# A change to a kernel

A Trainium2 kernel in raw Bass. Each change is traced through the code before it is run; then its result is given, and at the end why.

## The inputs

From the reference program:

~~~python
kernel_name = 'mk_conv_preact_d1_conv_nchw256_294fd3'
_drawn_inputs = setup_inputs
def setup_inputs(seed: int = 0):
    np.random.seed(seed)
    _w = jnp.asarray
    def _rec_inputs():
        import jax
        import jax.numpy as jnp
        _gk = jax.random.key(seed)
        x = -0.000125 + 0.9999 * jax.random.normal(jax.random.fold_in(_gk, 1), (32, 256, 64, 64), jnp.float32)
        return x
    x = _rec_inputs()
    def _L0_conv_setup():
        import jax, jax.numpy as jnp
        import numpy as np
        K = 3
        key = jax.random.key(seed)
        k1, k2 = jax.random.split(key)
        B, CIN, COUT, L = (32, 256, 256, 64)
        x = jax.random.normal(k1, (B, CIN, L, L), dtype=jnp.float32)
        rng = jnp.sqrt(jnp.asarray(1.0 / (CIN * K * K), dtype=jnp.float32))
        weight = (jax.random.uniform(k2, (COUT, CIN, K, K), dtype=jnp.float32) - 0.5) * 2.0 * rng
        return {'x': x, 'weight': weight}
    _L0_conv_all = _L0_conv_setup()
    _L0_conv_in = {k: v for k, v in _L0_conv_all.items() if k in ('weight', )}
    del _L0_conv_all
    return {
        "x": x,
        "L0_conv_weight": _L0_conv_in["weight"],
    }
def setup_inputs(seed=0):
    import zlib
    import numpy as np
    out = dict(_drawn_inputs(seed))
    spreads = {}
    factors = {}
    for name, (base, spread) in spreads.items():
        noise = np.random.default_rng([zlib.crc32(name.encode()), seed]).standard_normal(out[name].shape)
        drawn = base * np.exp(spread * noise) if base else spread * noise
        out[name] = jnp.asarray(drawn.astype(out[name].dtype))
    for name, factor in factors.items():
        out[name] = (out[name] * factor).astype(out[name].dtype)
    return out
~~~

## The kernel

This version passes the check below.

~~~python
import concourse.bass as bass
from concourse import mybir
from contextlib import ExitStack
def groupnorm_conv3x3_residual(nc: bass.Bass, x: bass.AP, weight: bass.AP, out: bass.AP):
    f32, f16, i32 = mybir.dt.float32, mybir.dt.float16, mybir.dt.int32
    ALU = mybir.AluOpType
    ACT = mybir.ActivationFunctionType
    AX = mybir.AxisListType
    IMAGES, C, H, W = x.shape
    P = 128
    CH = C // P
    GROUP = C // 32
    HALF = H // 2
    TILES = HALF // 4
    NPIX = TILES * W
    PIECE = HALF * W
    PAIRS = ((1, 2), (3, 4), (0, 5))
    KW = 3
    UCOL = KW * CH * C
    GN_EPS = 1e-5
    ROW_SCALE = 32.0
    TAP_SCALE = 2.0 ** 14
    SETS = 3
    LAST = IMAGES - 1
    x_v = x.rearrange("n (c p) (h r) w -> n h c p (r w)", p=P, h=2)
    out_v = out.rearrange("n (c p) (h r) w -> n h c p (r w)", p=P, h=2)
    w_v = weight.rearrange("(c p) i a b -> c p (i a b)", p=P)
    with ExitStack() as ctx:
        def sb(name, shape, dt):
            return ctx.enter_context(nc.sbuf_tensor(name, shape, dt))
        def sem(name):
            return ctx.enter_context(nc.semaphore(name))
        xbuf = sb("xbuf", [P, 2, 2, CH, PIECE], f32)
        xn = sb("xn", [P, HALF + 4, CH, W], f32)
        diff = sb("diff", [P, TILES, 4, CH, W], f32)
        vrow = sb("vrow", [P, TILES, 2, CH, W], f32)
        v_hi = sb("v_hi", [P, 3, TILES, 2, CH, W], f16)
        v_lo = sb("v_lo", [P, 3, TILES, 2, CH, W], f16)
        u_hi = sb("u_hi", [P, 6, UCOL], f16)
        u_lo = sb("u_lo", [P, 6, UCOL], f16)
        w_row0 = sb("w_row0", [P, UCOL], f32)
        w_row2 = sb("w_row2", [P, UCOL], f32)
        first = sb("first", [P, CH, 2, NPIX], f32)
        sumdiff = sb("sumdiff", [P, CH, TILES, 2, W], f32)
        junk = sb("junk", [P, 2, PIECE], f16)
        ident = sb("ident", [P, P], f32)
        group_avg = sb("group_avg", [P, P], f32)
        zrow = sb("zrow", [P, CH * W], f32)
        sums = sb("sums", [P, 2, CH], f32)
        negmean = sb("negmean", [P, CH], f32)
        gn = sb("gn", [P, 4, CH], f32)
        gain = sb("gain", [P, CH], f32)
        shift = sb("shift", [P, CH], f32)
        wmax = sb("wmax", [P, CH], f32)
        wpow = sb("wpow", [P, CH], f32)
        expmask = sb("expmask", [P, CH], i32)
        wrec = sb("wrec", [P, CH], f32)
        unsc = sb("unsc", [P, 4, CH], f32)
        wT = [w_row0[:, :], sumdiff[:, :, :, :, :].rearrange("p c t b w -> p (c t b w)")[:, 0:UCOL],
              w_row2[:, :]]
        wbuf = xbuf[:, 1].rearrange("p h c n -> p (h c n)")
        wraw = wbuf[:, 0:CH * C * 9].rearrange("p (c n) -> p c n", c=CH)
        mix = [wbuf[:, n * UCOL:(n + 1) * UCOL] for n in range(4)]
        prod = ctx.enter_context(nc.psum_tensor("prod", [P, SETS, 2, NPIX], f32))
        stat = ctx.enter_context(nc.psum_tensor("stat", [P, 512], f32))
        wt_banks = prod[:, :, :, :].rearrange("p s b n -> p (s b) n")
        w_loaded = [sem(f"w_loaded{c}") for c in range(CH)]
        x_loaded = [[sem(f"x_loaded{h}{c}") for c in range(CH)] for h in range(2)]
        stored = [[sem(f"stored{h}{c}") for c in range(CH)] for h in range(2)]
        const_step = sem("const_step")
        const_ready = sem("const_ready")
        wscale_step = sem("wscale_step")
        w_scaled = sem("w_scaled")
        w_turned = sem("w_turned")
        wt_ready = sem("wt_ready")
        mixed = sem("mixed")
        u_hi_ready = sem("u_hi_ready")
        u_ready = sem("u_ready")
        table_ready = sem("table_ready")
        sums_ready = sem("sums_ready")
        mean_ready = sem("mean_ready")
        negmean_ready = sem("negmean_ready")
        squares_ready = sem("squares_ready")
        var_ready = sem("var_ready")
        variance_ready = sem("variance_ready")
        root_ready = sem("root_ready")
        gn_step = sem("gn_step")
        gain_made = sem("gain_made")
        gain_ready = sem("gain_ready")
        norm_ready = sem("norm_ready")
        edge_copied = sem("edge_copied")
        pq_ready = sem("pq_ready")
        diff_ready = sem("diff_ready")
        vrow_ready = sem("vrow_ready")
        v_hi_ready = sem("v_hi_ready")
        v_ready = sem("v_ready")
        products_done = sem("products_done")
        first_ready = sem("first_ready")
        set_read = sem("set_read")
        rows_added = sem("rows_added")
        fours_added = sem("fours_added")
        def wait_all(eng, *needs):
            needs = [(s, n) for s, n in needs if not isinstance(n, int) or n > 0]
            for s, n in needs:
                if not isinstance(n, int):
                    eng.lower_val(n)
            for s, n in needs:
                eng.wait_ge(s, n)
        block = ctx.enter_context(nc.Block())
        @block.sync
        def _(sp):
            def load(i, par, h, c):
                sp.dma_start(xbuf[:, par, h, c, :], x_v[i, h, c]).then_inc(x_loaded[h][c], 16)
            def image(i, par, more):
                for h in range(2):
                    for c in range(CH):
                        sp.wait_ge(set_read, 12 * i + 6 * h + 4 + c + 1)
                        sp.dma_start(out_v[i, h, c], xbuf[:, par, h, c, :]).then_inc(stored[h][c], 16)
                    for c in range(CH if more else 0):
                        wait_all(sp, (stored[h][c], 16 * i + 16), (x_loaded[h][c], 16 * i + 32))
                        load(i + 2, par, h, c)
            for c in range(CH):
                sp.dma_start(wraw[:, c, :], w_v[c]).then_inc(w_loaded[c], 16)
            for c in range(CH):
                for h in range(2):
                    load(0, 0, h, c)
            sp.wait_ge(u_ready, 6)
            for h in range(2):
                for c in range(CH):
                    sp.wait_ge(x_loaded[h][c], 16)
                    load(1, 1, h, c)
            with sp.Fori(0, IMAGES // 2 - 1) as two:
                image(2 * two, 0, True)
                image(2 * two + 1, 1, True)
            image(LAST - 1, 0, False)
            image(LAST, 1, False)
            for h in range(2):
                for c in range(CH):
                    sp.wait_ge(stored[h][c], 16 * IMAGES)
        @block.gpsimd
        def _(pool):
            pool.memset(ident[:, :], 0.0).then_inc(const_step, 1)
            pool.memset(group_avg[:, :], 1.0 / (GROUP * H * W)).then_inc(const_step, 1)
            pool.memset(zrow[:, :], 0.0)
            pool.wait_ge(const_step, 2)
            pool.affine_select(out=ident[:, :], in_=ident[:, :], compare_op=ALU.not_equal, fill=1.0,
                               base=0, pattern=[[-1, P]], channel_multiplier=1).then_inc(const_step, 1)
            groups = group_avg[:, :].rearrange("p (g m) -> p g m", m=GROUP)
            pool.affine_select(out=groups, in_=groups, compare_op=ALU.is_ge, fill=0.0, base=0,
                               pattern=[[-GROUP, P // GROUP], [0, GROUP]],
                               channel_multiplier=1).then_inc(const_step, 1)
            pool.wait_ge(const_step, 4)
            pool.affine_select(out=groups, in_=groups, compare_op=ALU.is_ge, fill=0.0, base=GROUP - 1,
                               pattern=[[GROUP, P // GROUP], [0, GROUP]],
                               channel_multiplier=-1).then_inc(const_ready, 1)
        @block.scalar
        def _(act):
            def add_up(i, par):
                for c in range(CH):
                    wait_all(act, (x_loaded[0][c], 16 * (i + 1)), (x_loaded[1][c], 16 * (i + 1)),
                             (sums_ready, CH * i + c) if c else (squares_ready, CH * i))
                    nc.scalar.activation(junk[:, :, :], xbuf[:, par, :, c, :], ACT.Copy,
                                         accum_out=sums[:, 0, c:c + 1]).then_inc(sums_ready, 1)
            def square_up(i, par, c):
                wait_all(act, (squares_ready, CH * i + c) if c else (negmean_ready, i + 1))
                nc.scalar.activation(junk[:, :, :], xbuf[:, par, :, c, :], ACT.Square,
                                     bias=negmean[:, c:c + 1],
                                     accum_out=sums[:, 1, c:c + 1]).then_inc(squares_ready, 1)
            def root_up(i):
                act.wait_ge(variance_ready, i + 1)
                nc.scalar.activation(gn[:, 1, :], gn[:, 0, :], ACT.Sqrt).then_inc(root_ready, 1)
            def normalise(i, par, h):
                wait_all(act, (diff_ready, 2 * i + h), (gain_ready, i + 1 if h == 0 else 0))
                edge, other = (0, HALF + 1) if h == 0 else (HALF + 1, 0)
                flat = xn[:, :, :, :].rearrange("p r c w -> p r (c w)")
                if h == 1:
                    nc.scalar.activation(flat[:, other, :], flat[:, HALF, :],
                                         ACT.Copy).then_inc(edge_copied, 1)
                    act.wait_ge(edge_copied, i + 1)
                nc.scalar.activation(flat[:, edge, :], zrow[:, :], ACT.Copy)
                for c in range(CH):
                    rows = xbuf[:, par, h, c, :].rearrange("p (r w) -> p r w", w=W)
                    ins = nc.scalar.activation(xn[:, 1:HALF + 1, c, :], rows, ACT.Identity,
                                               bias=shift[:, c:c + 1], scale=gain[:, c:c + 1])
                    if h == 0:
                        ins = nc.scalar.activation(xn[:, other, c, :], xbuf[:, par, 1, c, 0:W],
                                                   ACT.Identity, bias=shift[:, c:c + 1],
                                                   scale=gain[:, c:c + 1])
                ins.then_inc(norm_ready, 1)
            def high_part(g, k):
                wait_all(act, (vrow_ready, g + 1), (products_done, 2 * g - 4))
                nc.scalar.activation(v_hi[:, k].rearrange("p t j c w -> p (t j c w)"),
                                     vrow[:, :, :, :, :].rearrange("p t j c w -> p (t j c w)"),
                                     ACT.Copy).then_inc(v_hi_ready, 1)
            def copy_first(u, k, c):
                q = 6 * u + 2 * k + c
                if k == 2:
                    return
                bank = prod[:, q_set(k, c), 0, :]
                wait_all(act, (products_done, q + 1), (set_read, q - 3 if k == 0 else q - 1))
                ins = nc.scalar.activation(first[:, c, 0, :], bank, ACT.Copy, scale=unsc[:, 0, c:c + 1])
                if k == 1:
                    ins = nc.scalar.activation(first[:, c, 1, :], bank, ACT.Copy,
                                               scale=unsc[:, 1, c:c + 1])
                ins.then_inc(first_ready, 1)
            def high_weights(n, j, src, factor):
                if n < 4:
                    act.wait_ge(mixed, (2, 3, 5, 6)[n])
                nc.scalar.activation(u_hi[:, j, :], src, ACT.Copy, scale=factor).then_inc(u_hi_ready, 1)
            def image(i, par, last=False):
                for s in range(6):
                    u, k, g = 2 * i + s // 3, s % 3, 6 * i + s
                    copy_first(u, k, 0)
                    if s == 3 and not last:
                        square_up(i + 1, 1 - par, 1)
                    copy_first(u, k, 1)
                    if not (last and s >= 4):
                        high_part(g + 2, (k + 2) % 3)
                    if s == 0:
                        normalise(i, par, 1)
                    if not last:
                        if s == 1:
                            add_up(i + 1, 1 - par)
                        if s == 2:
                            square_up(i + 1, 1 - par, 0)
                        if s == 3:
                            root_up(i + 1)
                            normalise(i + 1, 1 - par, 0)
            act.wait_ge(const_ready, 1)
            nc.scalar.activation(junk[:, 0, 0:1], zrow[:, 0:1], ACT.Sqrt).then_inc(table_ready, 1)
            act.wait_ge(table_ready, 1)
            add_up(0, 0)
            square_up(0, 0, 0)
            square_up(0, 0, 1)
            high_weights(0, 1, mix[1], -1.0 / 6)
            root_up(0)
            normalise(0, 0, 0)
            high_weights(1, 2, mix[2], -1.0 / 6)
            high_part(0, 0)
            high_weights(2, 3, mix[0], 1.0 / 24)
            high_weights(3, 4, mix[3], 1.0 / 24)
            high_part(1, 1)
            high_weights(4, 0, wT[0], 0.25)
            high_weights(5, 5, wT[2], 1.0)
            image(0, 0)
            with act.Fori(0, IMAGES // 2 - 1) as two:
                image(2 * two + 1, 1)
                image(2 * two + 2, 0)
            image(LAST, 1, last=True)
        @block.tensor
        def _(pe):
            def product_set(i, s, c, wait_weights=False):
                q = 12 * i + 2 * s + c
                k = s % 3
                if wait_weights:
                    pe.wait_ge(u_ready, 2 * (k + 1))
                wait_all(pe, (v_ready, 6 * i + s + 1 if c == 0 else 0), (set_read, q - SETS + 1))
                for b, j in enumerate(PAIRS[k]):
                    bank = prod[:, q_set(k, c), b, :].rearrange("p (t w) -> p t w", w=W)
                    n = 0
                    for kw in (1, 0, 2):
                        o0, o1 = max(0, 1 - kw), W - max(0, kw - 1)
                        for ci in range(CH):
                            col = (kw * CH + ci) * C + c * P
                            for u, v in ((u_hi, v_hi), (u_hi, v_lo), (u_lo, v_hi)):
                                ins = nc.tensor.matmul(bank[:, :, o0:o1], u[:, j, col:col + P],
                                                       v[:, k, :, b, ci, o0 + kw - 1:o1 + kw - 1],
                                                       start=(n == 0), stop=(n == 3 * KW * CH - 1))
                                n += 1
                ins.then_inc(products_done, 1)
            def group_mean(i):
                wait_all(pe, (sums_ready, CH * (i + 1)), (gain_ready, i))
                nc.tensor.matmul(stat[:, 0:CH], group_avg[:, :], sums[:, 0, :], start=True,
                                 stop=True).then_inc(mean_ready, 1)
            def group_var(i):
                pe.wait_ge(squares_ready, CH * (i + 1))
                nc.tensor.matmul(stat[:, CH:2 * CH], group_avg[:, :], sums[:, 1, :], start=True,
                                 stop=True).then_inc(var_ready, 1)
            def image(i, last=False, first=False):
                for s in range(6):
                    for c in range(CH):
                        product_set(i, s, c, wait_weights=first and s < 3 and c == 0)
                    if s == 2 and not last:
                        group_mean(i + 1)
                    if s == 3 and not last:
                        group_var(i + 1)
            pe.wait_ge(const_ready, 1)
            for tap in range(9):
                if tap >= 6:
                    pe.wait_ge(wt_ready, tap - 5)
                for c in range(CH):
                    if tap == 0:
                        pe.wait_ge(w_scaled, c + 1)
                    for ci in range(CH):
                        src = wraw[:, c, :].rearrange("p (i t) -> p i t", t=9)[:, ci * P:ci * P + P, tap]
                        ins = nc.tensor.transpose(
                            wt_banks[:, tap % 6, ci * C + c * P:ci * C + c * P + P], src, ident[:, :])
                ins.then_inc(w_turned, 1)
            group_mean(0)
            group_var(0)
            pe.wait_ge(wt_ready, 9)
            image(0, first=True)
            with pe.Fori(1, LAST) as i:
                image(i)
            image(LAST, last=True)
        @block.vector
        def _(dve):
            def centre(i):
                dve.wait_ge(mean_ready, i + 1)
                nc.vector.tensor_scalar(negmean[:, :], stat[:, 0:CH], -1.0, None,
                                        ALU.mult).then_inc(negmean_ready, 1)
            GN_STEPS = 4
            def variance(i):
                wait_all(dve, (var_ready, i + 1), (norm_ready, 2 * i))
                nc.vector.tensor_scalar(gn[:, 0, :], stat[:, CH:2 * CH], GN_EPS, None,
                                        ALU.add).then_inc(variance_ready, 1)
            def make_gain(i):
                step = GN_STEPS * i
                var, root, y, t = (gn[:, n, :] for n in range(4))
                dve.wait_ge(root_ready, i + 1)
                nc.vector.reciprocal(y, root).then_inc(gn_step, 1)
                dve.wait_ge(gn_step, step + 1)
                nc.vector.tensor_tensor(t, var, y, ALU.mult).then_inc(gn_step, 1)
                dve.wait_ge(gn_step, step + 2)
                nc.vector.tensor_tensor(root, t, y, ALU.mult).then_inc(gn_step, 1)
                dve.wait_ge(gn_step, step + 3)
                nc.vector.tensor_scalar(t, root, -0.5 * ROW_SCALE, 1.5 * ROW_SCALE, ALU.mult,
                                        ALU.add).then_inc(gn_step, 1)
                dve.wait_ge(gn_step, step + 4)
                nc.vector.tensor_tensor(gain[:, :], t, y, ALU.mult).then_inc(gain_made, 1)
                dve.wait_ge(gain_made, i + 1)
                nc.vector.tensor_tensor(shift[:, :], negmean[:, :], gain[:, :],
                                        ALU.mult).then_inc(gain_ready, 1)
            def transform(u, k):
                flat = xn[:, :, :, :].rearrange("p r c w -> p (r c w)")
                R = CH * W
                def rows(a, n):
                    return flat[:, a * R:(a + 4 * TILES) * R].rearrange(
                        "p (t m) -> p t m", t=TILES)[:, :, 0:n * R]
                def dif(a, n):
                    return diff[:, :, a:a + n, :, :].rearrange("p t r c w -> p t (r c w)")
                def vset(a, n):
                    return vrow[:, :, a:a + n, :, :].rearrange("p t j c w -> p t (j c w)")
                g = 3 * u + k
                if k == 0:
                    wait_all(dve, (norm_ready, u + 1), (vrow_ready, g))
                    nc.vector.scalar_tensor_tensor(dif(0, 2), rows(1, 2), -4.0, rows(3, 2), ALU.mult,
                                                   ALU.add).then_inc(pq_ready, 1)
                    wait_all(dve, (pq_ready, u + 1), (v_ready, g))
                    nc.vector.tensor_tensor(vset(0, 1), dif(1, 1), dif(0, 1), ALU.add)
                    nc.vector.tensor_tensor(vset(1, 1), dif(1, 1), dif(0, 1),
                                            ALU.subtract).then_inc(vrow_ready, 1)
                if k == 1:
                    dve.wait_ge(vrow_ready, g)
                    nc.vector.tensor_tensor(
                        diff[:, :, :, :, :].rearrange("p t r c w -> p (t r c w)"),
                        flat[:, 2 * R:(HALF + 2) * R], flat[:, 0:HALF * R],
                        ALU.subtract).then_inc(diff_ready, 1)
                    wait_all(dve, (diff_ready, u + 1), (v_ready, g))
                    nc.vector.scalar_tensor_tensor(vset(0, 1), dif(1, 1), 2.0, dif(2, 1), ALU.mult,
                                                   ALU.add)
                    nc.vector.scalar_tensor_tensor(vset(1, 1), dif(1, 1), -2.0, dif(2, 1), ALU.mult,
                                                   ALU.add).then_inc(vrow_ready, 1)
                if k == 2:
                    dve.wait_ge(v_ready, g)
                    nc.vector.scalar_tensor_tensor(vset(0, 2), dif(0, 2), -4.0, dif(2, 2), ALU.mult,
                                                   ALU.add).then_inc(vrow_ready, 1)
            def low_part(g, k):
                dve.wait_ge(v_hi_ready, g + 1)
                hi, lo = (v[:, k].rearrange("p t j c w -> p (t j c w)") for v in (v_hi, v_lo))
                nc.vector.tensor_tensor(lo, vrow[:, :, :, :, :].rearrange("p t j c w -> p (t j c w)"),
                                        hi, ALU.subtract).then_inc(v_ready, 1)
            def gather(u, par, h, k, c):
                q = 6 * u + 2 * k + c
                xr = xbuf[:, par, h, c, :].rearrange("p (t r w) -> p t r w", r=4, w=W)
                x2 = xbuf[:, par, h, c, :].rearrange("p (t s m) -> p t s m", s=2, m=2 * W)
                m = [prod[:, q_set(k, c), b, :].rearrange("p (t w) -> p t w", w=W) for b in range(2)]
                f = [first[:, c, b, :].rearrange("p (t w) -> p t w", w=W) for b in range(2)]
                sd = sumdiff[:, c, :, :, :].rearrange("p t b w -> p t (b w)")
                pos, neg, neg2 = (unsc[:, n, c:c + 1] for n in (0, 2, 3))
                if k < 2:
                    wait_all(dve, (first_ready, 4 * u + 2 * k + c + 1),
                             (fours_added, 2 * u + c - 1) if k == 0 else (rows_added, 2 * u + c + 1))
                    nc.vector.scalar_tensor_tensor(sumdiff[:, c, :, 0, :], m[1], pos, f[0], ALU.mult,
                                                   ALU.add)
                    nc.vector.scalar_tensor_tensor(sumdiff[:, c, :, 1, :], m[1], neg if k == 0 else neg2,
                                                   f[k], ALU.mult, ALU.add).then_inc(set_read, 1)
                if k == 0:
                    dve.wait_ge(set_read, q + 1)
                    both = sd.unsqueeze(2).broadcast_to([P, TILES, 2, 2 * W])
                    nc.vector.tensor_tensor(x2, x2, both, ALU.add).then_inc(rows_added, 1)
                if k == 1:
                    dve.wait_ge(set_read, q + 1)
                    nc.vector.tensor_tensor(x2[:, :, 0, :], x2[:, :, 0, :], sd, ALU.add)
                    nc.vector.scalar_tensor_tensor(x2[:, :, 1, :], sd, 4.0, x2[:, :, 1, :], ALU.mult,
                                                   ALU.add).then_inc(fours_added, 1)
                if k == 2:
                    wait_all(dve, (products_done, q + 1), (fours_added, 2 * u + c + 1))
                    nc.vector.scalar_tensor_tensor(xr[:, :, 0, :], m[0], pos, xr[:, :, 0, :], ALU.mult,
                                                   ALU.add)
                    nc.vector.scalar_tensor_tensor(xr[:, :, 3, :], m[1], pos, xr[:, :, 3, :], ALU.mult,
                                                   ALU.add).then_inc(set_read, 1)
            def image(i, par, last=False):
                for s in range(6):
                    u, h, k, g = 2 * i + s // 3, s // 3, s % 3, 6 * i + s
                    if s == 3 and not last:
                        centre(i + 1)
                    gather(u, par, h, k, 0)
                    ahead = not (last and s >= 4)
                    if ahead:
                        transform(2 * i + (s + 2) // 3, (k + 2) % 3)
                    gather(u, par, h, k, 1)
                    if s == 3 and not last:
                        variance(i + 1)
                    if ahead:
                        low_part(g + 2, (k + 2) % 3)
                    if s == 3 and not last:
                        make_gain(i + 1)
            nc.vector.memset(expmask[:, :], 0x7F800000).then_inc(wscale_step, 1)
            for c in range(CH):
                dve.wait_ge(w_loaded[c], 16)
                nc.vector.tensor_reduce(wmax[:, c:c + 1], wraw[:, c, :], AX.X, ALU.max,
                                        apply_absolute_value=True).then_inc(wscale_step, 1)
            dve.wait_ge(wscale_step, 3)
            nc.vector.tensor_tensor(wpow[:, :].bitcast(i32), wmax[:, :].bitcast(i32), expmask[:, :],
                                    ALU.bitwise_and).then_inc(wscale_step, 1)
            dve.wait_ge(wscale_step, 4)
            nc.vector.tensor_scalar(wmax[:, :], wpow[:, :], 2.0 ** -100, None,
                                    ALU.max).then_inc(wscale_step, 1)
            dve.wait_ge(wscale_step, 5)
            nc.vector.reciprocal(wrec[:, :], wmax[:, :]).then_inc(wscale_step, 1)
            for n, sign in enumerate((1.0, 2.0, -1.0, -2.0)):
                nc.vector.tensor_scalar(unsc[:, n, :], wmax[:, :], sign / (TAP_SCALE * ROW_SCALE), None,
                                        ALU.mult).then_inc(wscale_step, 1)
            dve.wait_ge(wscale_step, 10)
            for c in range(CH):
                nc.vector.tensor_scalar(wraw[:, c, :], wraw[:, c, :], wrec[:, c:c + 1], TAP_SCALE,
                                        ALU.mult, ALU.mult).then_inc(w_scaled, 1)
            def low_weights(n, j, src, factor):
                dve.wait_ge(u_hi_ready, n + 1)
                nc.vector.scalar_tensor_tensor(u_lo[:, j, :], src, factor, u_hi[:, j, :], ALU.mult,
                                               ALU.subtract).then_inc(u_ready, 1)
            for tap in range(9):
                dve.wait_ge(w_turned, tap + 1)
                a, b = divmod(tap, KW)
                nc.vector.tensor_copy(wT[a][:, b * CH * C:(b + 1) * CH * C],
                                      wt_banks[:, tap % 6, :]).then_inc(wt_ready, 1)
            dve.wait_ge(wt_ready, 9)
            w0, w1, w2 = wT
            nc.vector.tensor_tensor(mix[0], w0, w2, ALU.add).then_inc(mixed, 1)
            centre(0)
            dve.wait_ge(mixed, 1)
            nc.vector.tensor_tensor(mix[1], mix[0], w1, ALU.add).then_inc(mixed, 1)
            nc.vector.tensor_tensor(mix[2], mix[0], w1, ALU.subtract).then_inc(mixed, 1)
            nc.vector.scalar_tensor_tensor(mix[3], w2, 4.0, w0, ALU.mult, ALU.add).then_inc(mixed, 1)
            dve.wait_ge(mixed, 4)
            nc.vector.scalar_tensor_tensor(mix[0], w1, 2.0, mix[3], ALU.mult, ALU.add).then_inc(mixed, 1)
            variance(0)
            low_weights(0, 1, mix[1], -1.0 / 6)
            make_gain(0)
            dve.wait_ge(mixed, 5)
            nc.vector.scalar_tensor_tensor(mix[3], w1, -2.0, mix[3], ALU.mult, ALU.add).then_inc(mixed, 1)
            transform(0, 0)
            low_weights(1, 2, mix[2], -1.0 / 6)
            low_part(0, 0)
            transform(0, 1)
            low_weights(2, 3, mix[0], 1.0 / 24)
            low_weights(3, 4, mix[3], 1.0 / 24)
            low_part(1, 1)
            low_weights(4, 0, w0, 0.25)
            low_weights(5, 5, w2, 1.0)
            image(0, 0)
            with dve.Fori(0, IMAGES // 2 - 1) as two:
                image(2 * two + 1, 1)
                image(2 * two + 2, 0)
            image(LAST, 1, last=True)
def q_set(k, c):
    return (2 * k + c) % 3
_INS = ['x', 'L0_conv_weight']
_OUTS = [((32, 256, 64, 64), 'float32')]
def kernel(**inputs):
    import numpy as _np
    import concourse.bacc as _bacc
    from concourse import mybir as _mybir
    from concourse.bass_utils import run_bass_kernel_spmd as _run
    nc = _bacc.Bacc("TRN2", target_bir_lowering=False, num_devices=1)
    arrays, args = {}, []
    for name in _INS:
        a = _np.ascontiguousarray(inputs[name])
        arrays[f"in_{name}_dram"] = a
        args.append(nc.dram_tensor(f"in_{name}_dram", a.shape, _mybir.dt.from_np(a.dtype), kind="ExternalInput").ap())
    for i, (shape, dtype) in enumerate(_OUTS):
        dt = _mybir.dt.from_np(_np.dtype(dtype))
        args.append(nc.dram_tensor(f"out_{i}_dram", shape, dt, kind="ExternalOutput").ap())
    groupnorm_conv3x3_residual(nc, *args)
    r = _run(nc, [arrays], core_ids=[0])
    got = tuple(r.results[0][f"out_{i}_dram"] for i in range(len(_OUTS)))
    return got[0]
~~~

## The check

Each version is built for the chip and then run in the instruction-level simulator with its race detector on. The run must end, and the outputs must be finite and agree with the reference within bounds. A version can fail by a data race, a semaphore race, a deadlock, NaN or inf, wrong values, a read of memory that it has not written, or a refusal by the build. The simulator fills memory that was never written with NaN and refuses most reads of bytes that still belong to an earlier tile.

## Change 1, to the kernel above

~~~diff
--- before.py
+++ after.py
@@ -40,7 +40,7 @@
         u_lo = sb("u_lo", [P, 6, UCOL], f16)
         w_row0 = sb("w_row0", [P, UCOL], f32)
         w_row2 = sb("w_row2", [P, UCOL], f32)
-        first = sb("first", [P, CH, 2, NPIX], f32)
+        twice = sb("twice", [P, CH, TILES, W], f32)
         sumdiff = sb("sumdiff", [P, CH, TILES, 2, W], f32)
         junk = sb("junk", [P, 2, PIECE], f16)
         ident = sb("ident", [P, P], f32)
@@ -94,9 +94,13 @@
         vrow_ready = sem("vrow_ready")
         v_hi_ready = sem("v_hi_ready")
         v_ready = sem("v_ready")
-        products_done = sem("products_done")
-        first_ready = sem("first_ready")
+        started = sem("started")
+        seeded = sem("seeded")
+        summed = sem("summed")
+        ends_done = sem("ends_done")
+        sums_copied = sem("sums_copied")
         set_read = sem("set_read")
+        diff_made = sem("diff_made")
         rows_added = sem("rows_added")
         fours_added = sem("fours_added")
         def wait_all(eng, *needs):
@@ -114,7 +118,7 @@
             def image(i, par, more):
                 for h in range(2):
                     for c in range(CH):
-                        sp.wait_ge(set_read, 12 * i + 6 * h + 4 + c + 1)
+                        sp.wait_ge(set_read, 4 * i + 2 * h + c + 1)
                         sp.dma_start(out_v[i, h, c], xbuf[:, par, h, c, :]).then_inc(stored[h][c], 16)
                     for c in range(CH if more else 0):
                         wait_all(sp, (stored[h][c], 16 * i + 16), (x_loaded[h][c], 16 * i + 32))
@@ -187,22 +191,25 @@
                                                    ACT.Identity, bias=shift[:, c:c + 1],
                                                    scale=gain[:, c:c + 1])
                 ins.then_inc(norm_ready, 1)
-            def high_part(g, k):
-                wait_all(act, (vrow_ready, g + 1), (products_done, 2 * g - 4))
+            def high_part(g, k, freed=()):
+                wait_all(act, (vrow_ready, g + 1), *freed)
                 nc.scalar.activation(v_hi[:, k].rearrange("p t j c w -> p (t j c w)"),
                                      vrow[:, :, :, :, :].rearrange("p t j c w -> p (t j c w)"),
                                      ACT.Copy).then_inc(v_hi_ready, 1)
-            def copy_first(u, k, c):
-                q = 6 * u + 2 * k + c
-                if k == 2:
-                    return
-                bank = prod[:, q_set(k, c), 0, :]
-                wait_all(act, (products_done, q + 1), (set_read, q - 3 if k == 0 else q - 1))
-                ins = nc.scalar.activation(first[:, c, 0, :], bank, ACT.Copy, scale=unsc[:, 0, c:c + 1])
-                if k == 1:
-                    ins = nc.scalar.activation(first[:, c, 1, :], bank, ACT.Copy,
-                                               scale=unsc[:, 1, c:c + 1])
-                ins.then_inc(first_ready, 1)
+            def seed(u, k, c):
+                n = 4 * u + 2 * k + c
+                a, b = (prod[:, q_set(k, c), m, :] for m in range(2))
+                wait_all(act, (started, n + 1), (diff_made, n - 1))
+                nc.scalar.activation(b, a, ACT.Copy).then_inc(seeded, 1)
+                nc.scalar.activation(twice[:, c, :, :].rearrange("p t w -> p (t w)"), a, ACT.Copy,
+                                     scale=unsc[:, 1 + k, c:c + 1])
+            def copy_sum(u, k, c):
+                n = 4 * u + 2 * k + c
+                b = prod[:, q_set(k, c), 1, :].rearrange("p (t w) -> p t w", w=W)
+                wait_all(act, (summed, n + 1), (fours_added if k == 0 else rows_added,
+                                                2 * u + c - 1 if k == 0 else 2 * u + c + 1))
+                nc.scalar.activation(sumdiff[:, c, :, 0, :], b, ACT.Copy,
+                                     scale=unsc[:, 0, c:c + 1]).then_inc(sums_copied, 1)
             def high_weights(n, j, src, factor):
                 if n < 4:
                     act.wait_ge(mixed, (2, 3, 5, 6)[n])
@@ -210,12 +217,17 @@
             def image(i, par, last=False):
                 for s in range(6):
                     u, k, g = 2 * i + s // 3, s % 3, 6 * i + s
-                    copy_first(u, k, 0)
+                    if k < 2:
+                        seed(u, k, 0)
+                        seed(u, k, 1)
                     if s == 3 and not last:
                         square_up(i + 1, 1 - par, 1)
-                    copy_first(u, k, 1)
                     if not (last and s >= 4):
-                        high_part(g + 2, (k + 2) % 3)
+                        used = (summed, 4 * u + 2 * k) if k else (ends_done, 2 * u)
+                        high_part(g + 2, (k + 2) % 3, (used,))
+                    if k < 2:
+                        copy_sum(u, k, 0)
+                        copy_sum(u, k, 1)
                     if s == 0:
                         normalise(i, par, 1)
                     if not last:
@@ -249,25 +261,48 @@
             image(LAST, 1, last=True)
         @block.tensor
         def _(pe):
-            def product_set(i, s, c, wait_weights=False):
-                q = 12 * i + 2 * s + c
-                k = s % 3
+            def product(k, b, c, fresh):
+                bank = prod[:, q_set(k, c), b, :].rearrange("p (t w) -> p t w", w=W)
+                n = 0
+                for kw in (1, 0, 2):
+                    o0, o1 = max(0, 1 - kw), W - max(0, kw - 1)
+                    for ci in range(CH):
+                        col = (kw * CH + ci) * C + c * P
+                        for u, v in ((u_hi, v_hi), (u_hi, v_lo), (u_lo, v_hi)):
+                            ins = nc.tensor.matmul(bank[:, :, o0:o1], u[:, PAIRS[k][b], col:col + P],
+                                                   v[:, k, :, b, ci, o0 + kw - 1:o1 + kw - 1],
+                                                   start=(fresh and n == 0), stop=(n == 3 * KW * CH - 1),
+                                                   skip_group_check=True)
+                            n += 1
+                return ins
+            def prime():
+                pe.wait_ge(u_ready, 2)
+                for set_ in range(SETS):
+                    nc.tensor.matmul(prod[:, set_, 1, :], u_hi[:, 1, 0:P], u_hi[:, 1, 0:NPIX], start=True,
+                                     stop=True, skip_group_check=True)
+            def pair(i, s, wait_weights=False):
+                k, u = s % 3, 2 * i + s // 3
                 if wait_weights:
                     pe.wait_ge(u_ready, 2 * (k + 1))
-                wait_all(pe, (v_ready, 6 * i + s + 1 if c == 0 else 0), (set_read, q - SETS + 1))
-                for b, j in enumerate(PAIRS[k]):
-                    bank = prod[:, q_set(k, c), b, :].rearrange("p (t w) -> p t w", w=W)
-                    n = 0
-                    for kw in (1, 0, 2):
-                        o0, o1 = max(0, 1 - kw), W - max(0, kw - 1)
-                        for ci in range(CH):
-                            col = (kw * CH + ci) * C + c * P
-                            for u, v in ((u_hi, v_hi), (u_hi, v_lo), (u_lo, v_hi)):
-                                ins = nc.tensor.matmul(bank[:, :, o0:o1], u[:, j, col:col + P],
-                                                       v[:, k, :, b, ci, o0 + kw - 1:o1 + kw - 1],
-                                                       start=(n == 0), stop=(n == 3 * KW * CH - 1))
-                                n += 1
-                ins.then_inc(products_done, 1)
+                wait_all(pe, (v_ready, 6 * i + s + 1))
+                for c in range(CH):
+                    if (k, c) in ((0, 1), (1, 0)):
+                        wait_all(pe, (set_read, 2 * u - 1 + k))
+                    else:
+                        wait_all(pe, (sums_copied, 4 * u if k == 0 else 4 * u + 1))
+                    product(k, 0, c, True).then_inc(started, 1)
+                for c in range(CH):
+                    wait_all(pe, (seeded, 4 * u + 2 * k + c + 1))
+                    product(k, 1, c, False).then_inc(summed, 1)
+            def ends(i, s, wait_weights=False):
+                u = 2 * i + s // 3
+                if wait_weights:
+                    pe.wait_ge(u_ready, 6)
+                wait_all(pe, (v_ready, 6 * i + s + 1))
+                for c in range(CH):
+                    wait_all(pe, (sums_copied, 4 * u + 2 + c))
+                    product(2, 0, c, True)
+                    product(2, 1, c, True).then_inc(ends_done, 1)
             def group_mean(i):
                 wait_all(pe, (sums_ready, CH * (i + 1)), (gain_ready, i))
                 nc.tensor.matmul(stat[:, 0:CH], group_avg[:, :], sums[:, 0, :], start=True,
@@ -278,8 +313,10 @@
                                  stop=True).then_inc(var_ready, 1)
             def image(i, last=False, first=False):
                 for s in range(6):
-                    for c in range(CH):
-                        product_set(i, s, c, wait_weights=first and s < 3 and c == 0)
+                    if s % 3 < 2:
+                        pair(i, s, wait_weights=first and s < 3)
+                    else:
+                        ends(i, s, wait_weights=first and s < 3)
                     if s == 2 and not last:
                         group_mean(i + 1)
                     if s == 3 and not last:
@@ -299,6 +336,7 @@
             group_mean(0)
             group_var(0)
             pe.wait_ge(wt_ready, 9)
+            prime()
             image(0, first=True)
             with pe.Fori(1, LAST) as i:
                 image(i)
@@ -371,31 +409,27 @@
                 nc.vector.tensor_tensor(lo, vrow[:, :, :, :, :].rearrange("p t j c w -> p (t j c w)"),
                                         hi, ALU.subtract).then_inc(v_ready, 1)
             def gather(u, par, h, k, c):
-                q = 6 * u + 2 * k + c
                 xr = xbuf[:, par, h, c, :].rearrange("p (t r w) -> p t r w", r=4, w=W)
                 x2 = xbuf[:, par, h, c, :].rearrange("p (t s m) -> p t s m", s=2, m=2 * W)
                 m = [prod[:, q_set(k, c), b, :].rearrange("p (t w) -> p t w", w=W) for b in range(2)]
-                f = [first[:, c, b, :].rearrange("p (t w) -> p t w", w=W) for b in range(2)]
                 sd = sumdiff[:, c, :, :, :].rearrange("p t b w -> p t (b w)")
-                pos, neg, neg2 = (unsc[:, n, c:c + 1] for n in (0, 2, 3))
+                n, pos = 4 * u + 2 * k + c, unsc[:, 0, c:c + 1]
                 if k < 2:
-                    wait_all(dve, (first_ready, 4 * u + 2 * k + c + 1),
-                             (fours_added, 2 * u + c - 1) if k == 0 else (rows_added, 2 * u + c + 1))
-                    nc.vector.scalar_tensor_tensor(sumdiff[:, c, :, 0, :], m[1], pos, f[0], ALU.mult,
-                                                   ALU.add)
-                    nc.vector.scalar_tensor_tensor(sumdiff[:, c, :, 1, :], m[1], neg if k == 0 else neg2,
-                                                   f[k], ALU.mult, ALU.add).then_inc(set_read, 1)
+                    dve.wait_ge(sums_copied, n + 1)
+                    nc.vector.scalar_tensor_tensor(sumdiff[:, c, :, 1, :], sumdiff[:, c, :, 0, :],
+                                                   -1.0 - k, twice[:, c, :, :], ALU.mult,
+                                                   ALU.add).then_inc(diff_made, 1)
+                    dve.wait_ge(diff_made, n + 1)
                 if k == 0:
-                    dve.wait_ge(set_read, q + 1)
                     both = sd.unsqueeze(2).broadcast_to([P, TILES, 2, 2 * W])
                     nc.vector.tensor_tensor(x2, x2, both, ALU.add).then_inc(rows_added, 1)
                 if k == 1:
-                    dve.wait_ge(set_read, q + 1)
+                    dve.wait_ge(rows_added, 2 * u + c + 1)
                     nc.vector.tensor_tensor(x2[:, :, 0, :], x2[:, :, 0, :], sd, ALU.add)
                     nc.vector.scalar_tensor_tensor(x2[:, :, 1, :], sd, 4.0, x2[:, :, 1, :], ALU.mult,
                                                    ALU.add).then_inc(fours_added, 1)
                 if k == 2:
-                    wait_all(dve, (products_done, q + 1), (fours_added, 2 * u + c + 1))
+                    wait_all(dve, (ends_done, 2 * u + c + 1), (fours_added, 2 * u + c + 1))
                     nc.vector.scalar_tensor_tensor(xr[:, :, 0, :], m[0], pos, xr[:, :, 0, :], ALU.mult,
                                                    ALU.add)
                     nc.vector.scalar_tensor_tensor(xr[:, :, 3, :], m[1], pos, xr[:, :, 3, :], ALU.mult,
@@ -429,10 +463,10 @@
                                     ALU.max).then_inc(wscale_step, 1)
             dve.wait_ge(wscale_step, 5)
             nc.vector.reciprocal(wrec[:, :], wmax[:, :]).then_inc(wscale_step, 1)
-            for n, sign in enumerate((1.0, 2.0, -1.0, -2.0)):
+            for n, sign in enumerate((1.0, 2.0, 4.0)):
                 nc.vector.tensor_scalar(unsc[:, n, :], wmax[:, :], sign / (TAP_SCALE * ROW_SCALE), None,
                                         ALU.mult).then_inc(wscale_step, 1)
-            dve.wait_ge(wscale_step, 10)
+            dve.wait_ge(wscale_step, 9)
             for c in range(CH):
                 nc.vector.tensor_scalar(wraw[:, c, :], wraw[:, c, :], wrec[:, c:c + 1], TAP_SCALE,
                                         ALU.mult, ALU.mult).then_inc(w_scaled, 1)
~~~

### Trace

1. The hunks, in order.
   - `first` is replaced by `twice` [P, CH, TILES, W] f32, which shrinks SBUF.
   - `products_done` and `first_ready` go. `started`, `seeded`, `summed`, `ends_done`, `sums_copied` and `diff_made` come.
   - SP's store waits on `set_read` at `4*i + 2*h + c + 1`.
   - `high_part` takes its free condition as `freed`.
   - `copy_first` becomes `seed` (bank 0 to bank 1, bank 0 to `twice`) and `copy_sum` (bank 1 to `sumdiff[..., 0, :]`).
   - ACT's `image` order becomes seed, seed, [square_up], high_part, copy_sum, copy_sum.
   - PE's `product_set` becomes `product`, `prime`, `pair` and `ends`, with a dispatch in `image`. `prime()` runs before `image(0)`.
   - DVE's `gather` reads `sumdiff` and `twice` for k < 2, waiting on `sums_copied`.
   - `unsc` gets three factors, and the wait drops from 10 to 9.
   - DVE's own `image` lies between two hunks and is unchanged.

2. Shapes and constants. HALF = 32, TILES = 8, NPIX = 512, so each `prod[:, set, b, :]` is one 2 KiB bank. The `wscale_step` count is 1 memset + 2 reduces + and + max + reciprocal + 3 factors = 9, which matches the new wait. `unsc` slices 0, 1 and 2 hold 1, 2 and 4 times the scale. Slice 3 is no longer written, and its readers `neg` and `neg2` are removed.

3. Algebra. For k = 0, `twice` = 2a and the sum is a+b. The factor `-1.0 - k` = -1 gives 2a-(a+b) = a-b. For k = 1, `twice` = 4a and the factor is -2, giving 2a-2b, as the old `f[1]` and `neg2` did. The values agree.

4. Does the accumulation onto a ScalarE seed find its written bits set? The Trainium skill's PSUM page states that ScalarE writes leave the bits alone, and that a matmul without `first_mm` adds only where they are set. `prime` writes all 512 columns of bank 1 in each of the three sets with start=True. In `ends`, `product(2, 1, c, True)` begins with kw = 1, where o0 = 0 and o1 = 64, so its first matmul clears and then sets the whole bank again. The bits stay set, and the later `fresh=False` products add. `prime` reads `u_hi[:, 1, 0:512]`, written by `high_weights(0, 1, ...)` and covered by `pe.wait_ge(u_ready, 2)`.

5. Are the sets freed before reuse? `q_set` gives (0,0)→0, (0,1)→1, (1,0)→2, (1,1)→0, (2,0)→1, (2,1)→2.
   - (0,0) follows (1,1) of u-1: `sums_copied` 4u.
   - (0,1) follows (2,0) of u-1: `set_read` 2u-1.
   - (1,0) follows (2,1) of u-1: `set_read` 2u.
   - (1,1) follows (0,0): `sums_copied` 4u+1.
   - (2,0) follows (0,1): 4u+2. (2,1) follows (1,0): 4u+3.
   
   `set_read` now rises by two per half, which matches these numbers and SP's count. Each count equals the release of the prior user. While ACT reads bank 0 for `twice`, PE writes bank 1 or another set, so the banks differ.

6. Is `v_hi` freed for `high_part`? Step g overwrites the set used at g-1. At k = 0 the wait is `ends_done` 2u, at k = 1 `summed` 4u+2, at k = 2 `summed` 4u+4. Each covers the products of step g-1. The preamble calls for g = 0 and g = 1 have no earlier reader. `twice` is guarded by `(diff_made, n - 1)`, the reader two steps back with the same c.

7. Can the new ACT order run against the unchanged DVE order? Take image 0, s = 0, u = 0, k = 0. In the preamble DVE has run `transform(0, 0)` and `transform(0, 1)`. Each raises `vrow_ready` once, so it stands at 2.
   - PE: `pair(0, 0)` has `v_ready` ≥ 1 from `low_part(0, 0)`. It runs the two bank-0 products, and `started` reaches 2.
   - ACT: `seed(0,0,0)` and `seed(0,0,1)` wait for `started` 1 and 2 and `diff_made` -1 and 0. `wait_all` drops the non-positive counts, so both run and `seeded` = 2.
   - PE: both bank-1 products run, and `summed` = 2.
   - ACT: next comes `high_part(g + 2, (k + 2) % 3, (used,))`, that is `high_part(2, 2, ((ends_done, 0),))`. The zero count drops out. The remaining wait is `(vrow_ready, g + 1)` with g = 2, so `vrow_ready` ≥ 3.
   - DVE: its `image` first calls `gather(u, par, h, k, 0)`, whose first line for k < 2 is `dve.wait_ge(sums_copied, n + 1)`, so `sums_copied` ≥ 1.

8. Who can raise these? `vrow_ready` 3 comes only from `transform(0, 2)`, which DVE issues after that `gather`: `gather(u, par, h, k, 0)`, then `if ahead: transform(...)`. `sums_copied` 1 comes only from `copy_sum(0, 0, 0)`, which ACT issues after `high_part`. ACT waits for DVE's `transform` and DVE waits for ACT's `copy_sum`. Each is behind the other's wait in its own in-order stream.

9. Does anything else open the cycle? In the old code `copy_first(u, k, 0)` stood before `high_part` on ACT and raised `first_ready` to 1, so DVE's first gather could pass and reach `transform`. The second copy also stood before `high_part`, but needed nothing from DVE's pending transform. The new `copy_sum` for c = 0 stands after `high_part`, and no instruction before it raises `sums_copied`. The preamble supplies no third transform. The `last` exception for s ≥ 4 does not touch image 0. The cycle does not depend on timing.

10. PE after this point: `pair(0, 1)` has `v_ready` 2 from `low_part(1, 1)` and writes set 2. Then for (1,1) it waits for `sums_copied` ≥ 1 and stops as well. SP waits on `set_read` ≥ 1, which never comes. No path forward remains.

11. New operands. ACT reading fp32 PSUM and writing fp32 PSUM is permitted. DVE's new `scalar_tensor_tensor` has both inputs in SBUF starting at partition 0. Matmul outputs stay within one bank. No printed line shows a refusal by the build on operand rules.

12. Weighing. The bits, set counts, scales and buffer guards hold. The certain fault is the ACT/DVE cycle at image 0, step 0: `high_part(2, 2)` needs `vrow_ready` 3 while `gather(0, ..., 0, 0)` needs `sums_copied` 1. It comes before any store and on every schedule. The forecast is a deadlock.

Verdict before the run: it deadlocks (chance of passing: 3 in 100).

### Result

The version deadlocked.

~~~text
DeadlockException: Deadlock detected!
simulate(): machine quiescent with 54 timeline(s) still parked — deadlock:
  core 0 I-2388: parked on SemWait { wait: SyncWait { sync_type: semaphore, id: 141, ant_name: Some("sums_copied"), wait_mode: sem_ge_imm, wait_value: Some(1), wait_reg: None }, receive_overhead_ns: 7 }
  core 0 I-295: parked on SemWait { wait: SyncWait { sync_type: semaphore, id: 134, ant_name: Some("vrow_ready"), wait_mode: sem_ge_imm, wait_value: Some(3), wait_reg: None }, receive_overhead_ns: 8 }
  core 0 I-3002: parked on SemWait { wait: SyncWait { sync_type: semaphore, id: 96, ant_name: Some("barrier_Pool_Activation_PE_DVE_SP_gather"), wait_mode: sem_ge_imm, wait_value: Some(4), wait_reg: None }, receive_overhead_ns: 8 }
[cut]
~~~

## Trying a fix

Steps 7 and 8 found it: `vrow_ready` 3 is the wait of `high_part(2, 2)`, `sums_copied` 1 that of the first `gather`. The printed message is cut. A repair must run `copy_sum` for c = 0 before `high_part`, matching DVE's unchanged order.

~~~diff
--- before.py
+++ after.py
@@ -223,9 +223,10 @@
                     if s == 3 and not last:
                         square_up(i + 1, 1 - par, 1)
+                    if k < 2:
+                        copy_sum(u, k, 0)
                     if not (last and s >= 4):
                         used = (summed, 4 * u + 2 * k) if k else (ends_done, 2 * u)
                         high_part(g + 2, (k + 2) % 3, (used,))
                     if k < 2:
-                        copy_sum(u, k, 0)
                         copy_sum(u, k, 1)
                     if s == 0:
~~~

The early `copy_sum` needs `summed` from products whose seeds come earlier, and `fours_added` or `rows_added` from an earlier DVE step. It lets `gather` reach `transform`, then `high_part` and the second copy follow. All increments keep their numbers, and SBUF use is unchanged. The remaining risk is a second fault hidden so far, chiefly the accumulation onto ScalarE's seed or a missing buffer guard; the counts recomputed for both k values hold, so a pass is likely. Chance of passing: 84 in 100.

The patched version passed the check.

The pass confirms that this order removes the cycle and that the check finds no second fault behind it; the patched version was not run on a chip. The patch cures the fault. For k < 2, `high_part` now also stands behind the waits of `copy_sum(u, k, 0)`, and none of those needs the `transform` that `high_part` waits for. "A repair must run `copy_sum` for c = 0 before `high_part`" is too strong, since the code also allows issuing `transform` before DVE's first `gather`.

## Why change 1 failed

The deciding rule comes from the code: each engine takes its own stream in order, so a wait whose missing increment lies behind another engine's wait, which in turn needs an increment behind the first, can never be met. In the passing kernel `copy_first(u, k, 0)` stood before `high_part` and released the first gather. A chip would hang too (not run), since the Trainium skill's page on debugging hangs lists unsatisfiable semaphore waits as a cause.

The trace in hindsight. The forecast was right. Steps 7 and 8 decided it, and both hold: each missing increment lies behind the other engine's wait. The message shows the two awaited values; the counts reached, 2 for `vrow_ready` and 0 for `sums_copied`, come from the code. Step 9 correctly names the order that protected the passing kernel. One detail of step 2 is false: it calls `neg` a reader of `unsc` slice 3, but `neg` read slice 2 and `neg2` read slice 3. Both are removed, so the forecast does not depend on it. The pass of the patched version removes, for the simulator, the doubts of steps 4 to 6 and 11 about the seeded accumulation, the bank and buffer guards and the operands, since the repair only moves `copy_sum(u, k, 0)`; it settles none of them for a chip.

To carry over. When a change to a cross-engine handoff moves a copy behind another wait on one engine, run the first trip of both streams side by side. Check that the copy the consumer needs is issued before any wait on work that the consumer issues only afterwards.
